# A change to a kernel

A Trainium2 kernel in Tile for eight cores. Each change is traced through the code before it is run; then its result is given, and at the end why.

## The inputs

From the reference program:

~~~python
kernel_name = 'mk_prb_d1_jaxref_r8_d83dfd'
_drawn_inputs = setup_float32
def setup_float32(seed: int=0):
    np.random.seed(seed)
    _w = jnp.asarray
    def _L0_attn_setup():
        import jax, jax.numpy as jnp
        import numpy as np
        H = 32
        G = 8
        D = 128
        HID = 512
        THETA = 10000.0
        def _rope(x, pos):
            half = D // 2
            inv_freq = 1.0 / THETA ** (jnp.arange(0, half, dtype=jnp.float32) / half)
            ang = pos[:, None].astype(jnp.float32) * inv_freq[None, :]
            cos = jnp.cos(ang)[None, None]
            sin = jnp.sin(ang)[None, None]
            x1, x2 = (x[..., :half], x[..., half:])
            return jnp.concatenate([x1 * cos - x2 * sin, x1 * sin + x2 * cos], axis=-1)
        key = jax.random.key(0)
        ks = jax.random.split(key, 9)
        s = 0.02
        return {'hidden_states': jax.random.normal(ks[0], (1, 256, HID), jnp.float32), 'Wq': jax.random.normal(ks[1], (HID, H * D), jnp.float32) * s, 'bq': jnp.zeros((H * D,), jnp.float32), 'Wk': jax.random.normal(ks[2], (HID, G * D), jnp.float32) * s, 'bk': jnp.zeros((G * D,), jnp.float32), 'Wv': jax.random.normal(ks[3], (HID, G * D), jnp.float32) * s, 'bv': jnp.zeros((G * D,), jnp.float32), 'Wo': jax.random.normal(ks[4], (H * D, HID), jnp.float32) * s, 'bo': jnp.zeros((HID,), jnp.float32)}
    _L0_attn_in = _L0_attn_setup()
    def _L0_ffn_setup():
        import jax, jax.numpy as jnp
        import numpy as np
        ALPHA = 32
        R = 16
        SCALING = ALPHA / R
        key = jax.random.key(0)
        k1, k2, k3, k4 = jax.random.split(key, 4)
        B_, S, D = (4, 256, 512)
        H, r, O = (8, R, 512)
        x = jax.random.normal(k1, (B_, S, D), dtype=jnp.float32)
        A = jax.random.normal(k2, (H, r, D), dtype=jnp.float32) * 0.02
        Bm = jax.random.normal(k3, (H, O, r), dtype=jnp.float32) * 0.02
        Wr = jax.random.normal(k4, (H, D), dtype=jnp.float32) * 0.02
        br = jnp.zeros((H,), dtype=jnp.float32)
        return {'x': x, 'A': A, 'B': Bm, 'Wr': Wr, 'br': br}
    _L0_ffn_in = _L0_ffn_setup()
    _d = {'L0_attn_hidden_states': _L0_attn_in['hidden_states'], 'L0_attn_Wq': _L0_attn_in['Wq'], 'L0_attn_bq': _L0_attn_in['bq'], 'L0_attn_Wk': _L0_attn_in['Wk'], 'L0_attn_bk': _L0_attn_in['bk'], 'L0_attn_Wv': _L0_attn_in['Wv'], 'L0_attn_bv': _L0_attn_in['bv'], 'L0_attn_Wo': _L0_attn_in['Wo'], 'L0_attn_bo': _L0_attn_in['bo'], 'L0_ffn_A': _L0_ffn_in['A'], 'L0_ffn_B': _L0_ffn_in['B'], 'L0_ffn_Wr': _L0_ffn_in['Wr'], 'L0_ffn_br': _L0_ffn_in['br']}
    _x0 = _d['L0_attn_hidden_states']
    _d['L0_attn_hidden_states'] = jax.random.normal(jax.random.fold_in(jax.random.key(0), 1), (1, 1024, 512), dtype=_x0.dtype)
    del _x0
    return _d
def setup_float32(seed=0):
    import zlib
    import numpy as np
    out = dict(_drawn_inputs(seed))
    spreads = {'L0_attn_bq': (0.0, 0.8),
     'L0_attn_bk': (0.0, 0.8),
     'L0_attn_bv': (0.0, 0.1),
     'L0_attn_bo': (0.0, 0.1),
     'L0_ffn_br': (0.0, 0.1)}
    factors = {'L0_attn_Wq': 6.127, 'L0_attn_Wk': 5.973}
    for name, (base, spread) in spreads.items():
        noise = np.random.default_rng([zlib.crc32(name.encode()), seed]).standard_normal(out[name].shape)
        drawn = base * np.exp(spread * noise) if base else spread * noise
        out[name] = jnp.asarray(drawn.astype(out[name].dtype))
    for name, factor in factors.items():
        out[name] = (out[name] * factor).astype(out[name].dtype)
    return out
def setup_inputs():
    return {k: jnp.asarray(v).astype(jnp.bfloat16) for k, v in setup_float32(0).items()}
~~~

## The kernel

This version passes the check below.

~~~python
import numpy as np
import ml_dtypes
from concourse import mybir, bass
F32 = mybir.dt.float32
BF = mybir.dt.bfloat16
ACT = mybir.ActivationFunctionType
ALU = mybir.AluOpType
AX = mybir.AxisListType
ALL = ("core_a", "core_b", "hbm")
GROUPS = [list(range(8))]
S = 1024
HID = 512
D = 128
H = 4
KT = HID // 128
NT = S // 128
CW = HID // 8
EPS = 1e-5
SAFE_LO = 1e-30
SAFE_HI = 1e30
MASKED = -3.0e38
BLOCK = (2, 3)
def input_shard_spec():
    return {
        "L0_attn_Wq": (None, ALL),
        "L0_attn_bq": (ALL,),
        "L0_attn_Wk": (None, ALL),
        "L0_attn_bk": (ALL,),
        "L0_attn_Wv": (None, ALL),
        "L0_attn_bv": (ALL,),
        "L0_attn_Wo": (ALL, None),
        "L0_attn_bo": (ALL,),
        "L0_ffn_B": (None, ALL, None),
    }
def _tables():
    half = D // 2
    inv = (1.0 / 10000.0 ** (np.arange(half, dtype=np.float32) / half)).astype(np.float32)
    ang = inv[:, None] * np.arange(S, dtype=np.float32)[None, :]
    c, s = np.cos(ang), np.sin(ang)
    cos = np.concatenate([c, c], 0)
    sin = np.concatenate([s, -s], 0)
    return cos.astype(ml_dtypes.bfloat16), sin.astype(ml_dtypes.bfloat16)
def _consts():
    ident = np.eye(128, dtype=np.float32)
    return ident.astype(ml_dtypes.bfloat16)
def kernel(tc, ins, outs):
    nc = tc.nc
    x = ins["L0_attn_hidden_states"]
    out = outs[0]
    cos_np, sin_np = _tables()
    cos_d = nc.inline_tensor(cos_np, name="rope_cos")
    sin_d = nc.inline_tensor(sin_np, name="rope_sin")
    const_d = nc.inline_tensor(_consts(), name="pe_consts")
    pid = nc.sync.partition_id()
    with (
        tc.sbuf_pool(name="w", bufs=1) as wp,
        tc.sbuf_pool(name="st", bufs=2) as sp,
        tc.sbuf_pool(name="pp", bufs=24) as pp,
        tc.tile_pool(name="dp", bufs=2, space=bass.MemoryType.DRAM) as dp,
        tc.psum_pool(name="ps", bufs=3) as ps,
        tc.psum_pool(name="pm", bufs=3) as pm,
        tc.psum_pool(name="pc", bufs=1) as pc,
    ):
        warm = wp.tile([128, HID], BF, name="warm")
        nc.gpsimd.memset(warm[:], 0.0)
        epsc = wp.tile([128, 1], F32, name="epsc")
        nc.gpsimd.memset(epsc[:], EPS)
        wact = wp.tile([128, 1], F32, name="wact")
        nc.scalar.activation(wact[:], epsc[:], ACT.Abs_reciprocal_sqrt)
        v1 = wp.tile([128, NT, D + 1], BF, name="v1")
        nc.gpsimd.memset(v1[:, :, D:D + 1], 1.0)
        wps = ps.tile([128, HID], F32, name="wps", tag="s")
        def keep_warm(n):
            for _ in range(n):
                nc.tensor.matmul(wps[:], lhsT=warm[:, 0:128], rhs=warm[:], start=True, stop=True)
        cst = wp.tile([128, 128], BF, name="cst")
        ident = cst[:, 0:128]
        wk = wp.tile([128, KT, D], BF, name="wk")
        wv = wp.tile([128, KT, D], BF, name="wv")
        wq = wp.tile([128, KT, H * D], BF, name="wq")
        wo = wp.tile([128, H, HID], BF, name="wo")
        cos = wp.tile([128, S], BF, name="cos")
        sin = wp.tile([128, S], BF, name="sin")
        braw = wp.tile([8, D], BF, name="braw")
        xp = [wp.tile([128, 2, HID], BF, name=f"x{c}") for c in range(2)]
        xu = wp.tile([64, HID], BF, name="xu")
        xv2 = x[0].rearrange("(c t p) f -> c p t f", t=2, p=128)
        wqv = ins["L0_attn_Wq"][:, :].rearrange("(k p) n -> p k n", p=128)
        xo = wp.tile([128, NT, CW], BF, name="xo")
        a_raw = wp.tile([128, HID], BF, name="a_raw")
        wr_raw = wp.tile([8, HID], BF, name="wr_raw")
        b_raw = wp.tile([CW, 8, 16], BF, name="b_raw")
        bob = wp.tile([128, CW], BF, name="bob")
        brb = wp.tile([128, 8], BF, name="brb")
        def early_loads():
            nc.sync.dma_start(out=xp[0][:, 0], in_=xv2[0, :, 0])
            nc.scalar.dma_start(out=cst[:], in_=const_d[:, :])
            nc.sync.dma_start(out=xp[0][:, 1], in_=xv2[0, :, 1])
            nc.scalar.dma_start(out=wk[:], in_=ins["L0_attn_Wk"][:, :].rearrange("(k p) n -> p k n", p=128))
            nc.sync.dma_start(out=xp[1][:], in_=xv2[1])
            nc.sync.dma_start(out=wq[:, :, 0:256], in_=wqv[:, :, 0:256])
            nc.sync.dma_start(out=wq[:, :, 256:512], in_=wqv[:, :, 256:512])
            nc.gpsimd.dma_start(out=braw[4:5, :], in_=ins["L0_attn_bk"][:].rearrange("(h d) -> h d", d=D))
            nc.gpsimd.dma_start(out=braw[0:4, :], in_=ins["L0_attn_bq"][:].rearrange("(h d) -> h d", d=D))
            nc.gpsimd.dma_start(out=bvb[:], in_=ins["L0_attn_bv"][:].partition_broadcast(128))
            nc.gpsimd.dma_start(out=a_raw[:], in_=ins["L0_ffn_A"][:, :, :].rearrange("h r d -> (h r) d"))
            nc.sync.dma_start(out=xu[:], in_=x[0, bass.ds(pid * 64 + 512, 64), :])
            nc.sync.dma_start(out=wv[:], in_=ins["L0_attn_Wv"][:, :].rearrange("(k p) n -> p k n", p=128))
            nc.sync.dma_start(out=cos[:], in_=cos_d[:, :])
            nc.sync.dma_start(out=sin[:], in_=sin_d[:, :])
        def late_loads():
            nc.sync.dma_start(out=wo[:], in_=ins["L0_attn_Wo"][:, :].rearrange("(h p) n -> p h n", p=128))
            nc.sync.dma_start(out=wr_raw[:], in_=ins["L0_ffn_Wr"][:, :])
            nc.sync.dma_start(out=b_raw[:], in_=ins["L0_ffn_B"][:, :, :].rearrange("h o r -> o h r"))
            nc.sync.dma_start(out=xo[:], in_=x[0].rearrange("(i p) f -> p i f", p=128)[:, :, bass.ds(pid * CW, CW)])
            nc.sync.dma_start(out=bob[:], in_=ins["L0_attn_bo"][:].partition_broadcast(128))
            nc.sync.dma_start(out=brb[:], in_=ins["L0_ffn_br"][:].partition_broadcast(128))
        bcol = wp.tile([128, 8], F32, name="bcol")
        bvb = wp.tile([128, D], BF, name="bvb")
        def bias_columns():
            bt = pm.tile([128, 8], BF, name="bt", tag="m")
            nc.tensor.transpose(bt[:, 0:5], braw[0:5, :], ident[0:5, 0:5])
            nc.scalar.activation(bcol[:, 0:5], bt[:, 0:5], ACT.Copy)
        xns = {}
        xt = lambda t: xu[:] if t == "u" else xp[t // 2][:, t % 2, :]
        rows = lambda t: slice(0, 64) if t == "u" else slice(0, 128)
        xnTa = wp.tile([128, KT, S], BF, name="xnT")
        xnT = [xnTa[:, :, c * 256:c * 256 + 256] for c in range(4)]
        qkT = [wp.tile([128, H + 1, 256], BF, name=f"qkT{c}") for c in range(4)]
        lns = {}
        def bn(t):
            st = sp.tile([128, 6], F32, name="bst", tag="bst", bufs=5)
            nc.vector.bn_stats(st[rows(t)], xt(t))
            lns[t] = [st]
        def aggr(t):
            mv = sp.tile([128, 2], F32, name="mv", tag="mv", bufs=5)
            nc.vector.bn_aggr(mv[rows(t)], lns[t][0][rows(t)])
            rs = sp.tile([128, 1], F32, name="rs", tag="rs", bufs=5)
            nc.scalar.activation(rs[rows(t)], mv[rows(t), 1:2], ACT.Abs_reciprocal_sqrt, bias=epsc[rows(t)])
            lns[t] += [mv, rs]
        def norm(t):
            st, mv, rs = lns[t]
            xn = sp.tile([128, HID], BF, name="xn", tag="xn", bufs=5)
            nc.vector.tensor_scalar(xn[rows(t)], xt(t), mv[rows(t), 0:1], rs[rows(t)], op0=ALU.subtract, op1=ALU.mult)
            xns[t] = xn
        xuT = wp.tile([128, KT, 64], BF, name="xuT")
        def flip_upper():
            tp = pm.tile([128, KT, 64], BF, name="tu", tag="m")
            for k in range(KT):
                nc.tensor.transpose(tp[:, k, :], xns["u"][0:64, k * 128:(k + 1) * 128], ident[0:64, 0:64])
            nc.vector.tensor_copy(xuT[:], tp[:])
        def transpose_to(dst, xn, act=False, bank=None):
            if bank is None:
                tp = pm.tile([128, KT, 128], BF, name="tp", tag="m")
            else:
                tp = pc.tile([128, 2 * KT, 128], BF, name=f"tq{bank}", tag=f"c{bank}")[:, 0:KT]
            for k in range(KT):
                nc.tensor.transpose(tp[:, k, :], xn[:, k * 128:(k + 1) * 128], ident)
            if act:
                nc.scalar.activation(dst, tp[:], ACT.Copy)
            else:
                nc.vector.tensor_copy(dst, tp[:])
        def flip(t, xn, act):
            transpose_to(xnT[t // 2][:, :, (t % 2) * 128:(t % 2) * 128 + 128], xn, act, t % 2)
        groups = ((4, 0), (1, 2), (3,))
        rope_in = {}
        proj = {}
        def project_mm(c, gi, cols=slice(0, 256)):
            if c not in proj:
                proj[c] = [None] * 3, sp.tile([128, H + 1, 256], BF, name="qb", tag="qb", bufs=4)
            qs, qb = proj[c]
            if qs[gi] is None:
                if c == 3 and gi < 2:
                    qs[gi] = pc.tile([128, 2, 256], F32, name="q", tag=f"c{gi}")
                else:
                    qs[gi] = ps.tile([128, 2, 256], F32, name="q", tag="s")
            for n, u in enumerate(groups[gi]):
                w = wk if u == 4 else wq[:, :, u * D:(u + 1) * D]
                for k in range(KT):
                    nc.tensor.matmul(qs[gi][:, n, cols], lhsT=w[:, k, :], rhs=xnT[c][:, k, cols], start=k == 0, stop=k == KT - 1)
        def project_out_sb(c, gi):
            qs, qb = proj[c]
            for n, u in enumerate(groups[gi]):
                if c == 3 and gi > 0:
                    nc.vector.tensor_scalar(qb[:, u, :], qs[gi][:, n, :], bcol[:, u:u + 1], None, op0=ALU.add)
                else:
                    nc.scalar.activation(qb[:, u, :], qs[gi][:, n, :], ACT.Identity, bias=bcol[:, u:u + 1])
        def project_swap(c):
            qb = proj[c][1]
            sw = sp.tile([128, H + 1, 256], BF, name="sw", tag="sw", bufs=3)
            nc.sync.dma_start(out=sw[0:64], in_=qb[64:128])
            nc.sync.dma_start(out=sw[64:128], in_=qb[0:64])
            rope_in[c] = qb, sw
        def project(c, mid=None):
            for gi in range(3):
                project_mm(c, gi)
                project_out_sb(c, gi)
                if gi == 1 and mid:
                    mid()
            project_swap(c)
        def value_steps(c):
            vp = pm.tile([128, 2, D], F32, name="vp", tag="m")
            for a in range(2):
                for k in range(KT):
                    nc.tensor.matmul(vp[:, a], lhsT=xnT[c][:, k, a * 128:(a + 1) * 128], rhs=wv[:, k, :], start=k == 0, stop=k == KT - 1)
                if a == 0:
                    yield
            nc.vector.tensor_tensor(v1[:, 2 * c:2 * c + 2, 0:D], vp[:], bvb[:].unsqueeze(1).to_broadcast([128, 2, D]), op=ALU.add)
        def value(c):
            for _ in value_steps(c):
                pass
        ropes = {}
        def rope_cos(c, eng):
            qb = proj[c][1]
            ra = sp.tile([128, H + 1, 256], BF, name="ra", tag="ra")
            eng.tensor_tensor(ra[:], qb[:], table(cos, c), op=ALU.mult)
            ropes[c] = ra
        rope_out = {}
        def rope_rb(c):
            rope_out[c] = sp.tile([128, H + 1, 256], BF, name="rb", tag="rb")
            nc.vector.tensor_tensor(rope_out[c][:], rope_in[c][1][:], table(sin, c), op=ALU.mult)
        def rope_add(c):
            nc.vector.tensor_tensor(qkT[c][:], ropes[c][:], rope_out[c][:], op=ALU.subtract)
        def rope_sin(c):
            rope_rb(c)
            rope_add(c)
        def table(t, c):
            return t[:, c * 256:c * 256 + 256].unsqueeze(1).to_broadcast([128, H + 1, 256])
        scale = 1.0 / float(np.sqrt(D))
        probs = {}
        rall = wp.tile([128, NT, 2, 2], F32, name="rall")
        def score(i, j):
            s = ps.tile([128, 512], F32, name="s", tag="s")
            nc.tensor.matmul(s[:], lhsT=qkT[j // 2][:, 4, (j % 2) * 128:(j % 2) * 128 + 128], rhs=qkT[i // 2][:, 0:4, (i % 2) * 128:(i % 2) * 128 + 128], start=True, stop=True)
            p = pp.tile([128, H, 128], BF, name="p", tag="p")
            nc.scalar.activation(p[:].rearrange("p h q -> p (h q)"), s[:], ACT.Exp, scale=scale)
            if j == i:
                nc.gpsimd.affine_select(out=p[:], in_=p[:], pattern=[[0, H], [1, 128]], base=0, channel_multiplier=-1, compare_op=ALU.is_ge, fill=0.0)
            probs[i, j] = p
        ctx = {}
        def pv(i, h, j):
            if h == 0 and j == 0:
                ctx[i] = [pc.tile([128, 2, 256], F32, name=f"c{b}", tag=f"c{b}")[:, :, 0:D + 1] for b in range(2)]
            if i == NT - 1 and h == 3 and j == 0:
                ctx["h3"] = ps.tile([128, 2, 256], F32, name="c3", tag="s")[:, 0, 0:D + 1]
            dst = ctx["h3"] if i == NT - 1 and h == 3 else ctx[i][h // 2][:, h % 2, :]
            nc.tensor.matmul(dst, lhsT=probs[i, j][:, h, :], rhs=v1[:, j, :], start=j == 0, stop=j == i)
        ctn = {}
        ctT = {}
        def block_transpose(i):
            tr = sp.tile([128, 4, 32, H], BF, name="tr", tag="tr")
            nc.vector.transpose(tr[:].rearrange("p g c h -> p g h c"), ctn[i][:])
            ct = sp.tile([128, 4, 32 * H], BF, name="ctb", tag="ctb", bufs=3)
            scratch = dp.tile([4, 4, 32, 32 * H], BF, name="scratch", tag="scratch")
            nc.sync.dma_start(out=scratch[:].rearrange("g a r f -> (a r) g f"), in_=tr[:].rearrange("p g c h -> p g (c h)"))
            for g in range(4):
                nc.sync.dma_start(out=ct[32 * g:32 * g + 32], in_=scratch[g].rearrange("a r f -> r a f"))
            ctT[i] = ct[:].rearrange("p a (c h) -> p (a c) h", h=H)
        def normalise(i, b):
            c = ctx[i][b]
            r = rall[:, i, b]
            nc.vector.reciprocal(r, c[:, :, D])
            if i in BLOCK:
                if b == 0:
                    ctn[i] = sp.tile([128, 4, H, 32], BF, name="cnb", tag="cnb")
                nc.vector.tensor_tensor(
                    ctn[i][:, :, 2 * b:2 * b + 2, :].rearrange("p g h c -> p h g c"),
                    c[:, :, 0:D].rearrange("p h (g c) -> p h g c", g=4),
                    r.unsqueeze(2).unsqueeze(3).to_broadcast([128, 2, 4, 32]),
                    op=ALU.mult,
                )
                if b == 1:
                    block_transpose(i)
                return
            cn = sp.tile([128, 2, D], BF, name="cn", tag=f"cn{b}")
            nc.vector.tensor_tensor(cn[:], c[:, :, 0:D], r.unsqueeze(2).to_broadcast([128, 2, D]), op=ALU.mult)
            ctn[i, b] = cn
        def normalise_head(n):
            c = ctx[NT - 1][1][:, 0, :] if n == 0 else ctx["h3"]
            r = rall[:, NT - 1, 1, n:n + 1]
            nc.vector.reciprocal(r, c[:, D:D + 1])
            cn = sp.tile([128, D], BF, name="cnh", tag=f"cnh{n}")
            nc.vector.tensor_scalar(cn[:], c[:, 0:D], r, None, op0=ALU.mult)
            ctn["h", n] = cn
        def flip_head(n):
            tp = pm.tile([128, D], BF, name="ctp", tag="m")
            nc.tensor.transpose(tp[:], ctn["h", n][:], ident)
            ct = sp.tile([128, D], BF, name="cth", tag=f"cth{n}")
            nc.vector.tensor_copy(ct[:], tp[:])
            ctT["h", n] = ct
        def flip_ctx(i, b):
            tp = pm.tile([128, 2, D], BF, name="ctp", tag="m")
            for n in range(2):
                nc.tensor.transpose(tp[:, n, :], ctn[i, b][:, n, :], ident)
            ct = sp.tile([128, 2, D], BF, name="ct", tag=f"ct{b}")
            nc.vector.tensor_copy(ct[:], tp[:])
            ctT[i, b] = ct
        ops = {}
        def project_out(i, b):
            if b == 0:
                ops[i] = pm.tile([128, HID], F32, name="op", tag="m")
            for n in range(2):
                lhsT = ctT[i][:, :, 2 * b + n] if i in BLOCK else ctT[i, b][:, n, :]
                nc.tensor.matmul(ops[i][:], lhsT=lhsT, rhs=wo[:, 2 * b + n, :], start=b == 0 and n == 0, stop=b == 1 and n == 1)
            if b == 1:
                part = sp.tile([128, HID], BF, name="part", tag="part", bufs=3)
                nc.scalar.activation(part[:], ops[i][:], ACT.Copy)
                send(i, part)
        xoT = wp.tile([128, KT, 128], BF, name="xoT")
        def ffn_rows():
            nc.sync.dma_start(out=xoT[:], in_=xnTa[:, :, bass.ds(pid * 128, 128)])
        xb = wp.tile([128, NT, CW], F32, name="xb")
        def ffn_a():
            nc.gpsimd.tensor_tensor(xb[:], xo[:], bob[:].unsqueeze(1).to_broadcast([128, NT, CW]), op=ALU.add)
            wt = pm.tile([128, KT, 8], BF, name="wt", tag="m")
            for k in range(KT):
                nc.tensor.transpose(wt[:, k, :], wr_raw[:, k * 128:(k + 1) * 128], ident[0:8, 0:8])
            wrT = wp.tile([128, KT, 8], BF, name="wrT")
            nc.vector.tensor_copy(wrT[:], wt[:])
            return wrT
        aT = wp.tile([128, KT, 128], BF, name="aT")
        def ffn_at():
            tp = pm.tile([128, KT, 128], BF, name="ta", tag="m")
            for k in range(KT):
                nc.tensor.transpose(tp[:, k, :], a_raw[:, k * 128:(k + 1) * 128], ident)
            return (tp,)
        def ffn_at_out(tp):
            nc.scalar.activation(aT[:], tp[:], ACT.Copy)
        def ffn_b():
            bt2 = pm.tile([128, CW], BF, name="bt2", tag="m")
            nc.tensor.transpose(bt2[:], b_raw[:].rearrange("p h r -> p (h r)"), ident[0:CW, 0:CW])
            bT = wp.tile([128, CW], BF, name="bT")
            nc.scalar.activation(bT[:], bt2[:], ACT.Copy)
            return bT
        def ffn_c(wrT):
            lo = pm.tile([128, 256], F32, name="lo", tag="m")
            for k in range(KT):
                nc.tensor.matmul(lo[:, 128:136], lhsT=xoT[:, k, :], rhs=wrT[:, k, :], start=k == 0, stop=k == KT - 1)
            for k in range(KT):
                nc.tensor.matmul(lo[:, 0:128], lhsT=xoT[:, k, :], rhs=aT[:, k, :], start=k == 0, stop=k == KT - 1)
            low = sp.tile([128, 136], F32, name="low", tag="low")
            nc.vector.tensor_copy(low[:], lo[:, 0:136])
            lg = sp.tile([128, 8], F32, name="lg", tag="lg")
            nc.vector.tensor_tensor(lg[:], low[:, 128:136], brb[:], op=ALU.add)
            mx = sp.tile([128, 1], F32, name="mx", tag="mx")
            nc.vector.tensor_reduce(mx[:], lg[:], AX.X, ALU.max, negate=True)
            ex = sp.tile([128, 8], F32, name="ex", tag="ex")
            sm = sp.tile([128, 1], F32, name="sm", tag="sm")
            nc.scalar.activation(ex[:], lg[:], ACT.Exp, bias=mx[:], accum_out=sm[:])
            return low, ex, sm
        def ffn_d(low, ex, sm):
            rc = sp.tile([128, 1], F32, name="rc", tag="rc")
            nc.vector.reciprocal(rc[:], sm[:])
            sc = sp.tile([128, 8], F32, name="sc", tag="sc")
            nc.vector.tensor_scalar(sc[:], ex[:], rc[:], 16.0, op0=ALU.mult, op1=ALU.mult)
            ls = sp.tile([128, 8, 16], BF, name="ls", tag="ls")
            nc.vector.tensor_tensor(ls[:], low[:, 0:128].rearrange("p (h r) -> p h r", h=8), sc[:].unsqueeze(2).to_broadcast([128, 8, 16]), op=ALU.mult)
            return ls
        recv = wp.tile([128, NT, 9, CW], BF, name="recv")
        spans = [(0, 3), (4, 5), (6, 6), (7, 7)]
        ow = [wp.tile([128, b - a + 1, CW], BF, name=f"o{n}") for n, (a, b) in enumerate(spans)]
        evs = [wp.tile([128, b - a + 1, 8, CW], BF, name=f"ev{n}") for n, (a, b) in enumerate(spans)]
        lsA = wp.tile([128, 8, 128], BF, name="lsA")
        votes = wp.tile([1, 8, NT * H], F32, name="votes")
        ones = wp.tile([128, 1], BF, name="ones")
        nc.gpsimd.memset(ones[:], 1.0)
        ov = out[0].rearrange("(i p) f -> p i f", p=128)
        with tc.collective(replica_groups=GROUPS, shared_outs=[recv[:, i, 0:8, :] for i in range(NT)] + [t[:] for t in evs + [lsA, votes]] + [xnTa[:, :, 512:1024]], sems=15) as cc:
            def exchange(src, dst, sem):
                inc = cc.remote_dma_broadcast_einops(dst, src, remote_sem=sem, rearrange="R p (S f) -> S p R f")
                cc.wait_inc(sem, inc, acquire=[dst])
            def send(i, part):
                exchange(part[:], recv[:, i, 0:8, :], cc.sems[i])
            def reduce(*tiles):
                for i in tiles:
                    n = next(n for n, (a, b) in enumerate(spans) if a <= i <= b)
                    with nc.allow_low_precision(reason="nine addends summed in float32, rounded once"):
                        nc.vector.tensor_reduce(ow[n][:, i - spans[n][0], :], recv[:, i].rearrange("p r f -> p f r"), AX.X, ALU.add)
            def allgather(src, dst, sem, pattern):
                inc = cc.remote_dma_broadcast_einops(dst[:], src, remote_sem=sem, repeat=pattern)
                cc.wait_inc(sem, inc, acquire=[dst[:]])
            def gather(n):
                allgather(ow[n][:], evs[n], cc.sems[9 + n], "R p i f -> S p i R f")
            def store(n):
                a, b = spans[n]
                nc.sync.dma_start(out=ov[:, a:b + 1, :], in_=evs[n][:].rearrange("p i r f -> p i (r f)"))
            def ffn_e(ls):
                lt = pm.tile([128, 128], BF, name="lt", tag="m")
                nc.tensor.transpose(lt[:], ls[:].rearrange("p h r -> p (h r)"), ident)
                lsT = wp.tile([128, 128], BF, name="lsT")
                nc.vector.tensor_copy(lsT[:], lt[:])
                allgather(lsT[:], lsA, cc.sems[8], "R p f -> S p R f")
            def ffn_f(bT):
                acc = pm.tile([128, NT, CW], F32, name="acc", tag="m")
                for i in range(NT):
                    nc.tensor.matmul(acc[:, i, :], lhsT=lsA[:, i, :], rhs=bT[:], start=True, stop=True)
                nc.vector.tensor_tensor(recv[:, :, 8, :], acc[:], xb[:], op=ALU.add)
            ffn = []
            hcol = [slice(0, 320), slice(320, 512)]
            extra = {}
            def attend(i):
                nxt = [(i + 2, i + 2)] + [(i + 2, j) for j in range(i + 2)] if i + 2 < NT else []
                pvs = [(h, j) for h in range(H) for j in range(i + 1)]
                half = len(pvs) // 2
                every = len(pvs) / max(len(nxt), 1) if i > 1 else 1
                done = 0
                for n, (h, j) in enumerate(pvs):
                    while done < len(nxt) and n >= done * every:
                        score(*nxt[done])
                        done += 1
                    pv(i, h, j)
                    if n == half - 1:
                        normalise(i, 0)
                    if i < NT - 1 and n == len(pvs) - 1:
                        normalise(i, 1)
                    if i == NT - 1:
                        if n == 23:
                            normalise_head(0)
                        if n == 31:
                            normalise_head(1)
                        if n == 26:
                            flip_ctx(i, 0)
                        if n == 31:
                            flip_head(0)
                    if i - 1 not in BLOCK:
                        if n == (half // 2 if i < 6 else half // 2 + 3):
                            flip_ctx(i - 1, 0)
                            flip_ctx(i - 1, 1)
                        if n == (half + half // 2 if i < NT - 1 else 23):
                            project_out(i - 1, 0)
                            project_out(i - 1, 1)
                    if i - 2 in BLOCK and n == half + half // 2:
                        project_out(i - 2, 0)
                        project_out(i - 2, 1)
                    for f in extra.get((i, n * 8 // len(pvs)), ()) if n == 0 or n * 8 // len(pvs) != (n - 1) * 8 // len(pvs) else ():
                        f()
            with tc.manual_schedule():
                early_loads()
                keep_warm(5)
                bn(0)
                aggr(0)
                norm(0)
                bn(1)
                aggr(1)
                flip(0, xns[0], False)
                project_mm(0, 0, slice(0, 128))
                norm(1)
                flip(1, xns[1], True)
                for gi in range(1, 3):
                    project_mm(0, gi, slice(0, 128))
                bn(2)
                bn(3)
                aggr(2)
                aggr(3)
                norm(2)
                norm(3)
                bn("u")
                project_mm(0, 0, slice(128, 256))
                bias_columns()
                fa = ffn_at()
                project_out_sb(0, 0)
                flip(2, xns[2], False)
                aggr("u")
                project_mm(0, 1, slice(128, 256))
                project_out_sb(0, 1)
                flip(3, xns[3], False)
                norm("u")
                project_mm(0, 2, slice(128, 256))
                project_out_sb(0, 2)
                project_swap(0)
                value(0)
                ffn_at_out(*fa)
                project_mm(1, 0, slice(0, 128))
                flip_upper()
                project_mm(1, 0, slice(128, 256))
                project_out_sb(1, 0)
                allgather(xuT[:], xnTa[:, :, 512:1024].rearrange("p k (r c) -> p k r c", r=8), cc.sems[14], "R p k c -> S p k R c")
                rope_cos(0, nc.gpsimd)
                project_mm(1, 1)
                project_out_sb(1, 1)
                project_mm(1, 2)
                project_out_sb(1, 2)
                project_swap(1)
                value(1)
                nc.scalar.activation(wact[:], epsc[:], ACT.Exp)
                late_loads()
                project_mm(2, 0)
                project_out_sb(2, 0)
                project_mm(2, 1)
                project_out_sb(2, 1)
                rope_sin(0)
                project_mm(2, 2)
                project_out_sb(2, 2)
                project_swap(2)
                rope_cos(1, nc.gpsimd)
                rope_cos(2, nc.gpsimd)
                value(2)
                rope_sin(1)
                project_mm(3, 0)
                project_out_sb(3, 0)
                score(0, 0)
                score(1, 1)
                score(1, 0)
                project_mm(3, 1)
                project_out_sb(3, 1)
                project_mm(3, 2)
                project_out_sb(3, 2)
                project_swap(3)
                ffn_rows()
                value(3)
                rope_rb(2)
                score(2, 2)
                score(2, 0)
                score(2, 1)
                for h in range(H):
                    pv(0, h, 0)
                    if h % 2:
                        normalise(0, h // 2)
                ffn.append(ffn_a())
                rope_add(2)
                extra[1, 2] = [lambda: rope_cos(3, nc.gpsimd)]
                extra[2, 2] = [lambda: ffn.append(ffn_b())]
                extra[2, 4] = [lambda: ffn.append(ffn_c(ffn[0]))]
                extra[2, 7] = [lambda: ffn.append(ffn_d(*ffn[2]))]
                extra[3, 1] = [lambda: rope_rb(3)]
                extra[3, 4] = [lambda: ffn_e(ffn[3])]
                extra[3, 6] = [lambda: rope_add(3)]
                extra[4, 5] = [lambda: ffn_f(ffn[1])]
                extra[5, 1] = [lambda: reduce(0, 1)]
                extra[5, 4] = [lambda: reduce(2)]
                extra[6, 1] = [lambda: reduce(3), lambda: gather(0), lambda: store(0)]
                extra[6, 6] = [lambda: reduce(4)]
                extra[7, 3] = [lambda: reduce(5), lambda: gather(1), lambda: store(1)]
                for i in range(1, 6):
                    attend(i)
                attend(6)
                attend(7)
                oph = [ps.tile([128, w], F32, name="oph", tag="s") for w in (320, 192)]
                cth = [ctT[7, 0][:, 0, :], ctT[7, 0][:, 1, :], ctT["h", 0][:]]
                for h in range(3):
                    if h == 2:
                        flip_head(1)
                    for n in range(2):
                        nc.tensor.matmul(oph[n][:], lhsT=cth[h], rhs=wo[:, h, hcol[n]], start=h == 0, stop=False)
                for n in range(2):
                    nc.tensor.matmul(oph[n][:], lhsT=ctT["h", 1][:], rhs=wo[:, 3, hcol[n]], start=False, stop=True)
                part7 = sp.tile([128, HID], BF, name="part7", tag="part7")
                nc.scalar.activation(part7[:, hcol[0]], oph[0][:], ACT.Copy)
                nc.vector.tensor_copy(part7[:, hcol[1]], oph[1][:])
                send(7, part7)
                reduce(6)
                inside = wp.tile([128, NT * H], F32, name="inside")
                rflat = rall[:].rearrange("p i b h -> p (i b h)")
                nc.vector.tensor_scalar(inside[:], rflat, SAFE_HI, None, op0=ALU.is_le)
                good = wp.tile([128, NT * H], BF, name="good")
                nc.vector.scalar_tensor_tensor(good[:], rflat, SAFE_LO, inside[:], op0=ALU.is_ge, op1=ALU.mult)
                total = pm.tile([1, NT * H], F32, name="total", tag="m")
                nc.tensor.matmul(total[:], lhsT=ones[:], rhs=good[:], start=True, stop=True)
                mine = wp.tile([1, NT * H], F32, name="mine")
                nc.scalar.activation(mine[:], total[:], ACT.Copy)
                allgather(mine[:], votes, cc.sems[13], "R p f -> S p R f")
                gather(2)
                reduce(7)
                gather(3)
                store(2)
                store(3)
                vsum = wp.tile([1, 1], F32, name="vsum")
                nc.vector.tensor_reduce(vsum[:], votes[:].rearrange("p r f -> p (r f)"), AX.X, ALU.add)
                bad = wp.tile([1, 1], mybir.dt.int32, name="bad")
                nc.vector.tensor_scalar(bad[:], vsum[:], 8.0 * 128 * NT * H - 0.5, None, op0=ALU.is_lt)
                flag = nc.values_load(bad[0:1, 0:1], min_val=0, max_val=1)
        with tc.If(flag != 0, preferred_fallthrough_block=False):
            partf = wp.tile([128, NT, HID], BF, name="partf")
            for i in range(NT):
                n = (i + 1) * 128
                opf = pc.tile([128, HID], F32, name="opf", tag="c1")
                for h in range(H):
                    sc = sp.tile([128, S], F32, name="sc_f", tag="sc_f")
                    for k0 in range(0, n, 256):
                        w = min(256, n - k0)
                        sf = ps.tile([128, 256], F32, name="sf", tag="s")
                        nc.tensor.matmul(sf[:, 0:w], lhsT=qkT[i // 2][:, h, (i % 2) * 128:(i % 2) * 128 + 128], rhs=qkT[k0 // 256][:, 4, 0:w], start=True, stop=True)
                        nc.scalar.activation(sc[:, k0:k0 + w], sf[:, 0:w], ACT.Copy)
                    nc.gpsimd.affine_select(out=sc[:, n - 128:n], in_=sc[:, n - 128:n], pattern=[[-1, 128]], base=0, channel_multiplier=1, compare_op=ALU.is_ge, fill=MASKED)
                    mxf = sp.tile([128, 1], F32, name="mxf", tag="mxf")
                    nc.vector.tensor_reduce(mxf[:], sc[:, 0:n], AX.X, ALU.max)
                    nc.vector.tensor_scalar(sc[:, 0:n], sc[:, 0:n], mxf[:], None, op0=ALU.subtract)
                    pf = sp.tile([128, S], BF, name="pf", tag="pf")
                    smf = sp.tile([128, 1], F32, name="smf", tag="smf")
                    nc.scalar.activation(pf[:, 0:n], sc[:, 0:n], ACT.Exp, scale=scale, accum_out=smf[:])
                    rcf = sp.tile([128, 1], F32, name="rcf", tag="rcf")
                    nc.vector.reciprocal(rcf[:], smf[:])
                    nc.vector.tensor_scalar(pf[:, 0:n], pf[:, 0:n], rcf[:], None, op0=ALU.mult)
                    cf = pc.tile([128, 128], F32, name="cf", tag="c0")
                    for j in range(i + 1):
                        tf = pm.tile([128, 128], BF, name="tf", tag="m")
                        nc.tensor.transpose(tf[:], pf[:, j * 128:j * 128 + 128], ident)
                        pt = sp.tile([128, 128], BF, name="pt", tag="pt")
                        nc.vector.tensor_copy(pt[:], tf[:])
                        nc.tensor.matmul(cf[:], lhsT=v1[:, j, 0:D], rhs=pt[:], start=j == 0, stop=j == i)
                    ctf = sp.tile([128, 128], BF, name="ctf", tag="ctf")
                    nc.vector.tensor_copy(ctf[:], cf[:])
                    nc.tensor.matmul(opf[:], lhsT=ctf[:], rhs=wo[:, h, :], start=h == 0, stop=h == H - 1)
                nc.scalar.activation(partf[:, i, :], opf[:], ACT.Copy)
            recvf = wp.tile([128, NT, 8, CW], BF, name="recvf")
            evf = wp.tile([128, NT, 8, CW], BF, name="evf")
            with tc.collective(replica_groups=GROUPS, shared_outs=[recvf[:], evf[:]], sems=2) as cf2:
                inc = cf2.remote_dma_broadcast_einops(recvf[:], partf[:], remote_sem=cf2.sems[0], rearrange="R p i (S f) -> S p i R f")
                cf2.wait_inc(cf2.sems[0], inc, acquire=[recvf[:]])
                nc.vector.tensor_copy(recv[:, :, 0:8, :], recvf[:])
                of = wp.tile([128, NT, CW], BF, name="of")
                for i in range(NT):
                    with nc.allow_low_precision(reason="nine addends summed in float32, rounded once"):
                        nc.vector.tensor_reduce(of[:, i, :], recv[:, i].rearrange("p r f -> p f r"), AX.X, ALU.add)
                inc = cf2.remote_dma_broadcast_einops(evf[:], of[:], remote_sem=cf2.sems[1], repeat="R p i f -> S p i R f")
                cf2.wait_inc(cf2.sems[1], inc, acquire=[evf[:]])
                nc.sync.dma_start(out=ov[:, :, :], in_=evf[:].rearrange("p i r f -> p i (r f)"))
~~~

## The check

Each version is built for the chip and then run in the instruction-level simulator with its race detector on. The run must end, and the outputs must be finite and agree with the reference within bounds. A version can fail by a data race, a semaphore race, a deadlock, NaN or inf, wrong values, a read of memory that it has not written, or a refusal by the build. The simulator fills memory that was never written with NaN and refuses most reads of bytes that still belong to an earlier tile. Tile gives a tile its slot at its first write; tiles of one tag take their slots in the order in which the code first writes them, while other ready work may be reordered; a deadlock over slots is found when the kernel is built.

## Change 1, to the kernel above

~~~diff
--- before.py
+++ after.py
@@ -426,9 +426,12 @@
                         if n == (half // 2 if i < 6 else half // 2 + 3):
                             flip_ctx(i - 1, 0)
                             flip_ctx(i - 1, 1)
-                        if n == (half + half // 2 if i < NT - 1 else 23):
+                        if i != 2 and n == (half + half // 2 if i < NT - 1 else 23):
                             project_out(i - 1, 0)
                             project_out(i - 1, 1)
+                    if i == 3 and n == half:
+                        project_out(1, 0)
+                        project_out(1, 1)
                     if i - 2 in BLOCK and n == half + half // 2:
                         project_out(i - 2, 0)
                         project_out(i - 2, 1)
@@ -523,7 +526,7 @@
                 extra[2, 4] = [lambda: ffn.append(ffn_c(ffn[0]))]
                 extra[2, 7] = [lambda: ffn.append(ffn_d(*ffn[2]))]
                 extra[3, 1] = [lambda: rope_rb(3)]
-                extra[3, 4] = [lambda: ffn_e(ffn[3])]
+                extra[3, 6] = [lambda: ffn_e(ffn[3])]
                 extra[3, 6] = [lambda: rope_add(3)]
                 extra[4, 5] = [lambda: ffn_f(ffn[1])]
                 extra[5, 1] = [lambda: reduce(0, 1)]
~~~

### Trace

1. The hunks in order.
   - Hunk 1a adds `i != 2` to the `project_out(i - 1, ...)` condition in `attend`. It touches `ops[1]` (pm, tag "m", 3 slots), `part` (3 slots) and `cc.sems[1]`.
   - Hunk 1b adds `project_out(1, 0)` and `project_out(1, 1)` at `i == 3 and n == half`.
   - Hunk 2 changes the key of the `ffn_e` entry from `extra[3, 4]` to `extra[3, 6]`. It touches `lt` (tag "m"), `lsT`, `lsA` and `cc.sems[8]`.

2. Hunk 1: does `project_out(1, ...)` still run exactly once? In `attend(2)`, `pvs` has 4*3 = 12 entries and half is 6. The old call came at n = 9 and is now barred. In `attend(3)`, `pvs` has 16 entries and half is 8, so n = 8 is met once. The new test stands outside `if i - 1 not in BLOCK`, so i - 1 = 2 being in `BLOCK` does not bar it. It runs once.

3. Are its operands still live then? `flip_ctx(1, 0)` and `flip_ctx(1, 1)` run in `attend(2)` at n = 3 and write tags `ct0` and `ct1`, each with two slots from `bufs=2`. `flip_ctx(0, ...)` took the first slot of each in `attend(1)`. Blocks 2 and 3 use `ctb`, and `flip_ctx(4, ...)` is the next user, in `attend(5)`. Nothing takes the slots before n = 8 of `attend(3)`. This closes.

4. Does the move trouble the pm slots? `ops[1]` is now first written after `bt2` (key 2, 2) and `lo` (key 2, 4), whose readers are the `bT` activation and the `low` copy. Both readers precede it in the code. The next `ops` is `ops[2]` in `attend(4)`, and `part` of block 1 comes before it, so sends stay in the order 0, 1, 2. `ops[1]` is drained by the `part` activation right after its four matmuls, so no slot cycle forms. PSUM use is the same bank as before in the same tag.

5. Does `reduce(0, 1)` still follow the receive of block 1? It is `extra[5, 1]`, in `attend(5)`. `send(1, part)` issues and waits with `cc.wait_inc(sem, inc, acquire=[dst])` in `attend(3)`, before it in the code, on the same `cc.sems[1]`. This closes too.

6. Hunk 2: does key (3, 6) get reached? With 16 entries, `n * 8 // 16` is n // 2. It is 6 at n = 12, where the previous value is 5, so the entry is called once at n = 12.

7. What is in the entry? The lines now read:
   `extra[3, 6] = [lambda: ffn_e(ffn[3])]`
   `extra[3, 6] = [lambda: rope_add(3)]`
   `extra` is a plain dict, and the second assignment replaces the first list. At n = 12 only `rope_add(3)` runs. Is `ffn_e` called anywhere else? The only other appearance is its `def`. So `ffn_e` never runs on any core.

8. What goes with it? The removed work is the transpose into `lt`, the copy into `lsT`, `allgather(lsT[:], lsA, cc.sems[8], ...)` and its `cc.wait_inc`. Broadcast and wait disappear together on all eight cores, so no wait on `cc.sems[8]` is left without increments. A hang from this does not follow. `ls`, from `ffn_d`, merely has no reader.

9. Who else writes `lsA`? It is created by `wp.tile([128, 8, 128], BF, name="lsA")` and named in `shared_outs`. No memset or copy names it. The cores' broadcasts would have been its only writers, and every core has lost them.

10. Who reads it? `extra[4, 5] = [lambda: ffn_f(ffn[1])]` still runs. In `attend(4)` there are 20 entries, and n = 13 gives 104 // 20 = 5 while n = 12 gives 4, so it is called. It issues eight matmuls with `lhsT=lsA[:, i, :]`, over all 128 partitions and 1024 columns. `ffn[1]` is still `bT`, since `ffn_e` appended nothing, so no index error comes first. The matmuls therefore read bytes that nothing has written.

11. What would follow? The fill of NaN would pass through `acc` into `recv[:, :, 8, :]`, then through every `reduce` into `ow`, `evs` and the output. That NaN is downstream of the unwritten read. Whether the tool names the read or the NaN is not in the printed lines; nor is whether the builder objects to a tile with no writer.

12. Do the removed instructions disturb slots elsewhere? Tag "m" loses one allocation, `lt`, and later tiles simply take slots one turn earlier, each with a drained predecessor. `rope_add(3)` still runs before `score(6, 6)` of `attend(4)`? In `attend(3)` the next block is 5, whose scores use `qkT[2]`; `qkT[3]` is first used for block 6, in `attend(4)`. It is in time.

13. Weighing: the `project_out(1)` move is sound. The overwritten dict entry is certain on every schedule and every core: `ffn_f` reads `lsA`, which is never written. The forecast is a failure by that unwritten read, with NaN as its close alternative in naming and a build refusal less likely.

Verdict before the run: it reads memory that it has not written, or goes out of bounds (chance of passing: 2 in 100).

### Result

The version read memory that it had not written, or went out of bounds.

~~~text
concourse.bass_interp.WorkerFailure: Worker process crashed during simulation: 1 (exit code 1), 2 (exit code 1), 3 (exit code 1), 4 (exit code 1), 5 (exit code 1), 6 (exit code 1), 7 (exit code 1), 8 (exit code 1)
Worker 1 raised RuntimeError: Attempt to read data for sbuf tensor lsA_163 (id: 48) accessed memory that's uninitialized
(The other workers' errors are in this exception's `raised`, and on stderr.)
~~~

## Trying a fix

Steps 7, 9 and 10 found this fault: worker 1's uninitialized sbuf tensor `lsA_163` (id 48) is the `lsA` named there. The repair must keep both callbacks under key (3, 6); one list does so. No other `extra` key is assigned twice.

~~~diff
--- before.py
+++ after.py
@@ -527,6 +527,5 @@
                 extra[2, 7] = [lambda: ffn.append(ffn_d(*ffn[2]))]
                 extra[3, 1] = [lambda: rope_rb(3)]
-                extra[3, 6] = [lambda: ffn_e(ffn[3])]
-                extra[3, 6] = [lambda: rope_add(3)]
+                extra[3, 6] = [lambda: ffn_e(ffn[3]), lambda: rope_add(3)]
                 extra[4, 5] = [lambda: ffn_f(ffn[1])]
                 extra[5, 1] = [lambda: reduce(0, 1)]
~~~

At n = 12 of `attend(3)` both callbacks now run, so every core broadcasts into `lsA` and `ffn_f` waits for that count at n = 13 of `attend(4)`. `lt` again takes an "m" slot, after `ops[1]` and its `part` copy, and is drained by `lsT`. `rope_add(3)` still precedes the scores of block 6. A second fault in the moved `project_out(1, ...)` could have been hidden, but its slots and send order hold, so little risk remains. Chance of passing: 95 in 100.

The patched version passed the check.

The run confirms that with both callbacks in one list `lsA` is filled before `ffn_f` reads it; the patched version was not run on a chip. This cures the fault and gives up nothing of the change. "The repair must keep both callbacks under key (3, 6)" is too strong: a free key such as `extra[3, 5]` would also run `ffn_e`, though earlier than the change asks. No run tested the `project_out(1, ...)` hunks alone.

## Why change 1 failed

The deciding rule, that an unwritten read fails, comes from the stated check; that a second assignment to one dict key drops the first list is plain Python. Before the change `ffn_e` had a key of its own, `extra[3, 4]`.

The fault would remain on a chip (not run): by the code the matmuls would take whatever bytes SBUF held there, and `recv[:, :, 8, :]` would carry them into every output row.

The trace in hindsight. The forecast was right. Step 7 decided it by reading the two assignments to one key; steps 9 and 10 completed it. One step is false in its wording: step 5 says that `send(1, part)` waits in `attend(3)`. `cc.wait_inc` only declares that the semaphore will gain a count and holds no engine; it is the later read of `recv[:, 1]` in `reduce(0, 1)` that waits, because `acquire=[dst]` names those bytes. Its conclusion stands. Step 11 left open whether the read, the NaN or the builder would speak first; the message settles it as the read, in simulation. The `project_out(1, ...)` move cleared in steps 2 to 5 stays in the patched version, whose pass agrees with that clearance in the simulator.

To carry over. When a change re-keys an entry in a plain dict of scheduled callbacks, look for another assignment to the new key. The later one replaces the earlier, so find who else writes the buffers that the lost callback filled, whichever of the two it is.
